# A change to a kernel

A Trainium2 kernel in raw Bass. Each change is traced through the code before it is run; then its result is given, and at the end why.

## The inputs

From the reference program:

~~~python
kernel_name = 'mk_xattn_ffn_d1_seqx_r4_aa7a8a'
~~~

The reference program's inputs, by name, type and shape:

~~~text
x: float32 [4, 512, 512]
ctx_2048: float32 [4, 512, 512]
L0_xattn_ln_w: float32 [512]
L0_xattn_ln_b: float32 [512]
L0_xattn_wq: float32 [2048, 512]
L0_xattn_wq_scale: float32 []
L0_xattn_q_in_scale: float32 [512]
L0_xattn_wqx: float32 [2048, 512]
L0_xattn_wqx_scale: float32 []
L0_xattn_qx_in_scale: float32 [512]
L0_xattn_wk: float32 [1024, 512]
L0_xattn_wk_scale: float32 []
L0_xattn_k_in_scale: float32 [512]
L0_xattn_wv: float32 [1024, 512]
L0_xattn_wv_scale: float32 []
L0_xattn_v_in_scale: float32 [512]
L0_xattn_w_kv_x: float32 [2048, 512]
L0_xattn_qln_w: float32 [128]
L0_xattn_qln_b: float32 [128]
L0_xattn_kln_w: float32 [128]
L0_xattn_kln_b: float32 [128]
L0_xattn_qxln_w: float32 [128]
L0_xattn_qxln_b: float32 [128]
L0_xattn_kxln_w: float32 [128]
L0_xattn_kxln_b: float32 [128]
L0_xattn_wproj: float32 [512, 4096]
L0_xattn_proj_w_scale: float32 []
L0_xattn_proj_in_scale: float32 []
L0_xattn_proj_smooth: float32 [4096]
L0_ffn_wq_gate: int32 [1408, 512]
L0_ffn_s_gate: float32 [1408]
L0_ffn_wq_up: int32 [1408, 512]
L0_ffn_s_up: float32 [1408]
L0_ffn_wq_down: int32 [512, 1408]
L0_ffn_s_down: float32 [512]
~~~

## The kernel

This version passes the check below. Parts that the changes do not touch are left out, as marked.

~~~python
from contextlib import ExitStack
import numpy as np
import concourse.bass as bass
from concourse import mybir
F32 = mybir.dt.float32
BF16 = mybir.dt.bfloat16
I16 = mybir.dt.int16
I32 = mybir.dt.int32
ALU = mybir.AluOpType
ACT = mybir.ActivationFunctionType
AX_X = mybir.AxisListType.X
P = 128
B, T, DM = 4, 512, 512
NTOK = B * T
G, D = 8, 128
HPG = 2
NH = G * HPG
CH = DM // P
TT = T // P
HID = 1408
HC = HID // P
SETS = 4
GW = 8 * D
HEADS = 2 * HPG
UNITS = HEADS * TT
TILES = 2 * TT
EPS = 1e-5
FP8_MAX = 448.0
EXPONENT = 0x7F80
MIN_BINADE = 2.0 ** -6
KEEP4 = 24.0
FREE = 1
W_FREE = 2
Z_FREE = 2 * 2
COLS = {}
# ... lines 36 to 39 left out
NCOLS = sum(n for _, n in COLS.values())
def block_kernel(nc, x, ctx_t, w_group, w_proj, w_gate, w_up, w_down, cols, s_down, out):
    x_tiles = x.rearrange("(b t p) d -> b p t d", b=B, p=P)
# ... lines 43 to 45 left out
    heads_dram = nc.dram_tensor("quantised_heads", (B, G, P, HEADS * T), BF16, kind="Internal").ap()
    stack = ExitStack()
    with stack:
        def sb(name, shape, dt):
            return stack.enter_context(nc.sbuf_tensor(name, shape, dt))
        def psum(name):
            return stack.enter_context(nc.psum_tensor(name, [P, 512], F32))
        def sem(name):
            return stack.enter_context(nc.semaphore(name))
# ... lines 55 to 62 left out
        pscale = sb("pscale", [P, 1], F32)
# ... lines 64 to 78 left out
            def __init__(self, region):
                self.region, self.at = region, 0
            def __call__(self, shape, dt):
                n = int(np.prod(shape)) * (2 if dt in (F32, I32) else 1)
                v = self.region[:, self.at:self.at + n]
                self.at += n
                if dt != BF16:
                    v = v.bitcast(dt)
                if len(shape) == 1:
                    return v
                names = "abcde"[:len(shape)]
                return v.rearrange(f"p ({' '.join(names)}) -> p {' '.join(names)}",
                                   **{k: s for k, s in zip(names[1:], shape[1:])})
        def c_(name, i=0, n=1):
            at = COLS[name][0] + i
            return col[:, at:at + n]
        carve = Carve(wide)
        xq = carve([SETS, CH, NTOK], BF16)
        ctx_hi = carve([CH, NTOK], BF16)
        ctx_lo = carve([CH, NTOK], BF16)
        PART, PAR = CH * GW, 2 * CH * GW
        w_bf = carve([2 * PAR], BF16)
        carve = Carve(wide)
        wp = carve([G * HEADS, DM], BF16)
        wgu = carve([CH, 2 * HID], BF16)
        wd = carve([HC, DM], BF16)
        stage = carve([2, 4096], F32)
        h_hi = carve([HC, T], BF16)
        h_lo = carve([HC, T], BF16)
        zt_hi = carve([CH, T], BF16)
        zt_lo = carve([CH, T], BF16)
        carve = Carve(stage.rearrange("p a b -> p (a b)").bitcast(BF16))
        silu = carve([2, T], F32)
        hid = carve([2, T], F32)
        scaled = carve([2, DM], F32)
        carve = Carve(local)
        x_in = carve([2, TT, DM], F32)
        z1 = carve([TT, DM], F32)
        z2 = carve([TT, DM], F32)
        y4 = carve([2, SETS * T], BF16)
        mag4 = carve([SETS * T], BF16)
        sum4 = carve([SETS * T], BF16)
        ctx_raw = carve([NTOK], F32)
# ... lines 122 to 124 left out
        carve = Carve(local)
# ... lines 126 to 129 left out
        pt_hi = carve([2, TT, T], BF16)
        pt_lo = carve([2, TT, T], BF16)
        heads = carve([HEADS, T], BF16)
        y = carve([2, T], BF16)
        mag = carve([T], BF16)
        summed = carve([T], BF16)
        sq = carve([3 * D], F32)
        qn = carve([2, 3 * D], F32)
        qk_full = carve([3 * D], F32)
        p_exp = carve([2, T], F32)
        p_norm = carve([2, T], F32)
        carve = Carve(local)
        heads_in = carve([G, HEADS, T], BF16)
        x1 = carve([2 * TT * DM], F32)
        x_res = carve([TT, DM], F32)
        z3 = carve([TT, DM], F32)
        y_out = carve([2, DM], F32)
        sdown = carve([DM], F32)
        ps_s = [psum(f"ps_s{i}") for i in range(2)]
        ps_pt = [psum(f"ps_pt{i}") for i in range(2)]
        ps_pj = [psum(f"ps_pj{i}") for i in range(2)]
        ps_qt = psum("ps_qt")
        ps_o = psum("ps_o")
        ps_up = [ps_qt, ps_o]
        def raw(c):
            return w_raw[:, bass.ds((c % 2) * GW, GW)]
        waited_act = sem("waited_act")
        waited_dve = sem("waited_dve")
        cols_in = sem("cols_in")
        ident_zero = sem("ident_zero")
        ones_set = sem("ones_set")
        const_ready = sem("const_ready")
        scales_ready = sem("scales_ready")
        x_loaded = sem("x_loaded")
        ctx_loaded = sem("ctx_loaded")
        ctx_hi_done = sem("ctx_hi_done")
        ctx_lo_done = sem("ctx_lo_done")
# ... lines 167 to 187 left out
        qn_done = sem("qn_done")
        qt_done = sem("qt_done")
        full_done = sem("full_done")
# ... lines 191 to 202 left out
        heads_stored = sem("heads_stored")
        stage_loaded = [sem(f"stage_loaded{i}") for i in range(2)]
        stage_done = sem("stage_done")
        sdown_in = sem("sdown_in")
        heads_back = sem("heads_back")
        x_back = sem("x_back")
        pj_done = sem("pj_done")
# ... lines 210 to 213 left out
        gate_done = sem("gate_done")
        up_done = sem("up_done")
        silu_done = sem("silu_done")
        hid_done = sem("hid_done")
        hhi_done = sem("hhi_done")
        hlo_done = sem("hlo_done")
        down_done = sem("down_done")
        scaled_done = sem("scaled_done")
        out_ready = sem("out_ready")
        out_stored = [sem(f"out_stored{i}") for i in range(2)]
        LN_STEPS = 2 * TT
        QUANT_STEPS = 4
        N_STAGE, PROJ_PIECES, GATE_UP_PIECES = 10, 4, 4
        SLOTS = B * UNITS
        GROUP_TILES = B * TILES
        GROUP_HEADS = B * HEADS
        MAX_LAG, EXP_LAG, SUM_LAG, NORM_LAG = 1, 1, 2, 2
        TURN_LAG, HI_LAG, LO_LAG = 3, 4, 4
        PV_LAG, Y_LAG, QUANT_LAG, STORE_LAG = 6, 9, 10, 11
        SQ_LAG, VAR_LAG, QN_LAG = 1, 1, 2
        QT_LAG, QK_LAG, REST_LAG = 5, 6, 6
        PREP_FIRST, PREP_STEP = 4, 10
        SUMS_LAG, CENTRE_LAG, SCALE_LAG, W_HI_LAG, W_LO_LAG = 2, 2, 3, 4, 5
        TAIL = 4 + STORE_LAG
        STAGE_SLOTS = [SLOTS - UNITS + 2 + 3 * n for n in range(PROJ_PIECES)]
        CONVERT_LAG = 6
        def slots(last):
            return range(SLOTS + (TAIL if last else 0))
        def unit_at(slot, lag, first):
            u = slot - lag
            return [u] if u < SLOTS and (u >= 0 or not first) else []
        def head_at(slot, lag, first):
            u = slot - lag - (TT - 1)
            return [u // TT] if u % TT == 0 and u < SLOTS and (u >= 0 or not first) else []
        def tile_at(slot, lag, first, last):
            k, odd = divmod(slot - lag - 1, 2)
            n = GROUP_TILES - TILES if last else GROUP_TILES
            return [k] if not odd and k < n and (k >= 0 or not first) else []
        def prep_at(slot, lag, last):
            return [c for c in range(CH) if PREP_FIRST + PREP_STEP * c + lag == slot and not last]
        def tile_place(k):
            return (k // TILES + 1) % 2, k % TILES
        def stage_pieces(wp_d, wg_d, wu_d, wd_d):
            pieces = []
            wp_v = wp_d.rearrange("(f p) n -> p f n", p=P)
            for i in range(4):
                pieces.append((wp_v[:, 8 * i:8 * i + 8], wp[:, 8 * i:8 * i + 8], 0.0))
            for k, src in enumerate((wg_d, wu_d)):
                v = src.rearrange("(c p) n -> p c n", p=P)
                for i in range(2):
                    pieces.append((v[:, 2 * i:2 * i + 2], wgu[:, 2 * i:2 * i + 2, k * HID:(k + 1) * HID], -128.0))
            v = wd_d.rearrange("(c p) n -> p c n", p=P)
            pieces.append((v[:, 0:6], wd[:, 0:6], -128.0))
            pieces.append((v[:, 6:HC], wd[:, 6:HC], -128.0))
            return pieces
        block = stack.enter_context(nc.Block())
        @block.sync
        def _(sp):
            for first in (x_loaded, w_loaded, heads_stored, *out_stored):
                sp.sem_inc(first, 16 * FREE)
            sp.dma_start(col[:], cols).then_inc(cols_in, 16)
            def load_x(b):
                sp.wait_ge(x_loaded, 16 * (b + FREE))
                sp.wait_ge(ln_z, 2 * b - 3 + Z_FREE)
                x_dst = local[:, bass.ds((b % 2) * (2 * TT * DM), 2 * TT * DM)].bitcast(F32)
                sp.dma_start(x_dst.rearrange("p (t d) -> p t d", t=TT),
                             x_tiles[bass.ds(b, 1)].rearrange("o p t d -> (o p) t d")).then_inc(x_loaded, 16)
            def load_chunks(b):
                sp.wait_ge(w_loaded, 16 * (b + FREE))
                sp.wait_ge(w_ready, b - 1 + W_FREE)
                sp.dma_start(raw(b), wg_chunks[0, bass.ds(b, 1)].rearrange("o p n -> (o p) n")).then_inc(w_loaded, 16)
                sp.wait_ge(ctx_lo_done, b + FREE)
                sp.dma_start(ctx_raw[:], ctx_chunks[bass.ds(b, 1)].rearrange("o p t -> (o p) t")).then_inc(ctx_loaded, 16)
            load_x(0)
# ... lines 288 to 291 left out
            def stage_load(n):
                src, dst, _ = pieces[n]
                if n >= 2:
                    sp.wait_ge(stage_done, n - 1)
                rows, width = src.shape[1], src.shape[2]
                view = stage[:, n % 2, 0:rows * width].bitcast(src.dtype)
                sp.dma_start(view.rearrange("p (r w) -> p r w", w=width), src).then_inc(stage_loaded[n % 2], 16)
            pieces = stage_pieces(w_proj, w_gate, w_up, w_down)
            def group(g, first, last):
                for slot in slots(last):
                    for c in prep_at(slot, -PREP_FIRST, last):
                        sp.wait_ge(w_loaded, 16 * (CH * g + CH + c + FREE))
                        sp.wait_ge(w_ready, CH * g + CH + c - 1 + W_FREE)
                        src = wg_chunks[bass.ds(g + 1, 1), c].rearrange("o p n -> (o p) n")
                        sp.dma_start(raw(c), src).then_inc(w_loaded, 16)
                    for H in head_at(slot, STORE_LAG, first):
                        if H % HEADS == HEADS - 1:
                            sp.wait_ge(heads_done, GROUP_HEADS * g + H + 1)
                            dst = heads_dram[H // HEADS % B, bass.ds(g + H // GROUP_HEADS, 1)]
                            sp.dma_start(dst.rearrange("o p n -> (o p) n"), heads.rearrange("p h t -> p (h t)"))\
                                .then_inc(heads_stored, 16)
                    if last and slot in STAGE_SLOTS:
                        if slot == STAGE_SLOTS[0]:
                            sp.wait_ge(proj_done, GROUP_TILES * G)
                        stage_load(STAGE_SLOTS.index(slot))
            group(0, True, False)
            with sp.Fori(1, G - 1) as g:
                group(g, False, False)
            group(G - 1, False, True)
            sp.wait_ge(heads_done, B * HEADS * G)
            sp.dma_start(sdown[:], s_down).then_inc(sdown_in, 16)
            sp.wait_ge(heads_stored, 16 * (B * G + FREE))
            sp.dma_start(heads_in.rearrange("p g h t -> p g (h t)"),
                         heads_dram[0].rearrange("g p n -> p g n")).then_inc(heads_back, 16)
            sp.dma_start(x_res[:], x_tiles[0]).then_inc(x_back, 16)
            for n in range(PROJ_PIECES, N_STAGE):
                stage_load(n)
            def store(b, tt):
                sp.wait_ge(out_ready, TT * b + tt + 1)
                dst = out_tiles[b, tt] if isinstance(b, int) else out_tiles[bass.ds(b, 1), tt].rearrange("o p d -> (o p) d")
                sp.dma_start(dst, y_out[:, tt % 2]).then_inc(out_stored[tt % 2], 16)
            with sp.Fori(1, B) as b:
                sp.wait_ge(pj_done, TT * b)
                sp.dma_start(heads_in.rearrange("p g h t -> p g (h t)"),
                             heads_dram[bass.ds(b, 1)].rearrange("o g p n -> p (o g) n")).then_inc(heads_back, 16)
                sp.wait_ge(x1_done, TT * b)
                sp.dma_start(x_res[:], x_tiles[bass.ds(b, 1)].rearrange("o p t d -> (o p) t d")).then_inc(x_back, 16)
                for tt in range(TT):
                    store(b - 1, tt)
            for tt in range(TT):
                store(B - 1, tt)
            for stored in out_stored:
                sp.wait_ge(stored, 16 * (B * TT // 2 + FREE))
        @block.tensor
        def _(pe):
            mm, tr = nc.tensor.matmul, nc.tensor.transpose
            pe.wait_ge(const_ready, 1)
            with pe.Fori(0, B) as b:
                pe.wait_ge(ln_z, 2 * b + 2 + Z_FREE)
                for c in range(CH):
# ... lines 352 to 355 left out
                    last.then_inc(zt_done, 1)
            def w_at(par, part, c, at, n):
                start = part * PART + c * GW + at
                return w_bf[:, bass.ds(par * PAR, PAR)][:, start:start + n]
            def project(b, i, half, par, t):
                c0 = i % TT
                tok = slice(b * T + c0 * P, b * T + (c0 + 1) * P)
                dst = ps_pj[i % 2]
                if half == 0 and not (isinstance(t, int) and t < 2):
                    pe.wait_ge(qn_done, t - 1)
                cross = i >= TT
                jobs = []
                if not cross:
                    jobs.append((0, 256, [(xq[:, 0, c, tok], c, part) for c in range(CH) for part in range(2)]))
                    jobs.append((256, 128, [(xq[:, 2, c, tok], c, part) for c in range(CH) for part in range(2)]))
                    jobs.append((384, 128, [(xq[:, 3, c, tok], c, part) for c in range(CH) for part in range(2)]))
                else:
                    jobs.append((0, 256, [(xq[:, 1, c, tok], c, part) for c in range(CH) for part in range(2)]))
                    jobs.append((256, 256, [(ctx_hi[:, c, tok], c, part) for c in range(CH) for part in range(2)] +
                                           [(ctx_lo[:, c, tok], c, 0) for c in range(CH)]))
                for at, n, terms in (jobs[:1] if half == 0 else jobs[1:]):
                    for k, (lhs, c, part) in enumerate(terms):
                        last = mm(dst[:, at:at + n], lhs, w_at(par, part, c, cross * 512 + at, n),
                                  start=(k == 0), stop=(k == len(terms) - 1))
                if half == 1:
                    last.then_inc(proj_done, 1)
            def turn_qk(i, t):
                pe.wait_ge(qn_done, t + 1)
                pe.wait_ge(full_done, t)
                for h in range(3):
                    last = tr(ps_qt[:, h * D:(h + 1) * D], qn[:, i % 2, h * D:(h + 1) * D], ident[:])
                last.then_inc(qt_done, 1)
            pe.wait_ge(w_ready, CH + W_FREE)
            pe.wait_ge(xq_done, B * CH)
            pe.wait_ge(ctx_lo_done, CH + FREE)
            for i in range(TILES):
                for half in range(2):
                    project(0, i, half, 0, i)
                if i >= 1:
                    turn_qk(i - 1, i - 1)
            turn_qk(TILES - 1, TILES - 1)
            def group(g, first, last):
                for slot in slots(last):
                    for u in unit_at(slot, PV_LAG + TT - 1, first):
                        H, tc = u // TT, u % TT
                        b, head = H // HEADS, H % HEADS
                        cross = head // HPG
                        if tc == 0:
                            pe.wait_ge(ptlo_done, SLOTS * g + TT * (H + 1))
                            pe.wait_ge(y_done, GROUP_HEADS * g + H + FREE)
                        vh, vl = v_hi[:, b % 2, cross, tc], v_lo[:, b % 2, cross, tc]
                        ph, pl = pt_hi[:, H % 2, tc], pt_lo[:, H % 2, tc]
                        mm(ps_o[:], vh, ph, start=(tc == 0), stop=False)
                        mm(ps_o[:], vh, pl, start=False, stop=False)
                        last_mm = mm(ps_o[:], vl, ph, start=False, stop=(tc == TT - 1))
                        if tc == TT - 1:
                            last_mm.then_inc(pv_done, 1)
                    for k in tile_at(slot, QT_LAG, first, last):
                        turn_qk(tile_place(k)[1], GROUP_TILES * g + TILES + k)
                    k, half = slot // 2, slot % 2
                    if k < (GROUP_TILES - TILES if last else GROUP_TILES):
                        b, i = k // TILES, k % TILES
                        if k == GROUP_TILES - TILES and half == 0:
                            pe.wait_ge(w_ready, CH * g + 2 * CH + W_FREE)
                        project((b + 1) % B, i, half, (g + 1) % 2 if b == B - 1 else g % 2, GROUP_TILES * g + TILES + k)
                    for u in unit_at(slot, 0, first):
                        b, head, qt = u // UNITS, u // TT % HEADS, u % TT
                        cross, hh = head // HPG, head % HPG
                        if u % (UNITS // 2) == 0:
                            pe.wait_ge(qklo_done, TILES * (B * g + b) + TT * (1 + cross))
                        if not first or u >= 2:
                            pe.wait_ge(exp_done, SLOTS * g + u - 1)
                        qs = slice(qt * P, (qt + 1) * P)
                        q_h, q_l = qk_hi[:, b % 2, cross, hh, qs], qk_lo[:, b % 2, cross, hh, qs]
                        k_h, k_l = qk_hi[:, b % 2, cross, 2], qk_lo[:, b % 2, cross, 2]
                        mm(ps_s[u % 2][:], q_h, k_h, start=True, stop=False)
                        mm(ps_s[u % 2][:], q_h, k_l, start=False, stop=False)
                        mm(ps_s[u % 2][:], q_l, k_h, start=False, stop=True).then_inc(s_done, 1)
                    for u in unit_at(slot, TURN_LAG, first):
                        pe.wait_ge(norm_done, SLOTS * g + u + 1)
                        if not first or u >= 2:
                            pe.wait_ge(ptlo_done, SLOTS * g + u - 1)
                        for tc in range(TT):
                            last_tr = tr(ps_pt[u % 2][:, tc * P:(tc + 1) * P], p_norm[:, u % 2, tc * P:(tc + 1) * P],
                                         ident[:])
                        last_tr.then_inc(pt_done, 1)
            group(0, True, False)
            with pe.Fori(1, G - 1) as g:
                group(g, False, False)
            group(G - 1, False, True)
            def out_projection(b):
                pe.wait_ge(heads_back, 16 * (b + 1))
                for tt in range(TT):
                    if tt >= 2:
                        pe.wait_ge(x1_done, TT * b + tt - 1)
                    for f in range(G * HEADS):
                        last = mm(ps_s[tt % 2][:], heads_in[:, f // HEADS, f % HEADS, tt * P:(tt + 1) * P], wp[:, f],
                                  start=(f == 0), stop=(f == G * HEADS - 1))
                    last.then_inc(pj_done, 1)
            def turn_z(b):
                pe.wait_ge(ln_z, 2 * B + b + 1 + Z_FREE)
                for tt in range(TT):
                    if tt >= 2:
                        pe.wait_ge(ztlo_done, TT * b + tt - 1)
                    for c in range(CH):
                        last = tr(ps_pt[tt % 2][:, c * P:(c + 1) * P], z3[:, tt, c * P:(c + 1) * P], ident[:])
                    last.then_inc(z3t_done, 1)
            def gate_up(b):
                pe.wait_ge(ztlo_done, TT * (b + 1))
                for m in range(HC):
                    for k, bank, signal in ((0, ps_pj[m % 2], gate_done), (1, ps_up[m % 2], up_done)):
                        if m >= 2:
                            pe.wait_ge(hid_done, HC * b + m - 1)
                        for c in range(CH):
                            w = wgu[:, c, k * HID + m * P:k * HID + (m + 1) * P]
                            mm(bank[:], w, zt_hi[:, c], start=(c == 0), stop=False)
                            last = mm(bank[:], w, zt_lo[:, c], start=False, stop=(c == CH - 1))
                        last.then_inc(signal, 1)
            def down(b, overlapped):
                pe.wait_ge(hlo_done, HC * (b + 1))
                for tt in range(TT):
                    if tt >= 2:
                        pe.wait_ge(scaled_done, TT * b + tt - 1)
                    elif overlapped:
                        pe.wait_ge(x1_done, TT * (b + 1) + tt + 3)
                    for m in range(HC):
                        ts = slice(tt * P, (tt + 1) * P)
                        mm(ps_s[tt % 2][:], h_hi[:, m, ts], wd[:, m], start=(m == 0), stop=False)
                        last = mm(ps_s[tt % 2][:], h_lo[:, m, ts], wd[:, m], start=False, stop=(m == HC - 1))
                    last.then_inc(down_done, 1)
            pe.wait_ge(stage_done, PROJ_PIECES)
            out_projection(0)
            turn_z(0)
            pe.wait_ge(stage_done, N_STAGE)
            gate_up(0)
            with pe.Fori(1, B) as b:
                out_projection(b)
                down(b - 1, True)
                turn_z(b)
                gate_up(b)
            down(B - 1, False)
        @block.scalar
        def _(act):
            a = nc.scalar.activation
            act.sem_inc(y_done, FREE)
            def weight_hi(par, c, count):
                act.wait_ge(w_scaled, count)
                act.sem_inc(waited_act, 1)
                a(w_bf[:, bass.ds(par * PAR + c * GW, GW)], raw(c), ACT.Copy).then_inc(w_hi_done, 1)
# ... lines 505 to 522 left out
            def squares(i, t):
                act.wait_ge(proj_done, t + 1)
                act.wait_ge(red_done, t)
                a(sq[:], ps_pj[i % 2][:, 0:3 * D], ACT.Square).then_inc(sq_done, 1)
            def v_part(b, i, t):
                a(v_hi[:, b % 2, i // TT, i % TT], ps_pj[i % 2][:, 3 * D:4 * D], ACT.Copy).then_inc(vhi_done, 1)
            def qk_part(b, i, t):
                act.wait_ge(qt_done, t + 1)
                act.wait_ge(qklo_done, t)
                cross, ts = i // TT, slice((i % TT) * P, (i % TT + 1) * P)
                w, bias = qscaled[:, 2 * cross:2 * cross + 1], qscaled[:, 2 * cross + 1:2 * cross + 2]
                kw, kb = ("kxln_w", "kxln_b") if cross else ("kln_w", "kln_b")
                q_in, k_in = ps_qt[:, 0:2 * D], ps_qt[:, 2 * D:3 * D]
                a(qk_hi[:, b % 2, cross, 0:2, ts], q_in.rearrange("p (h t) -> p h t", h=2), ACT.Identity, bias=bias, scale=w)
                a(qk_hi[:, b % 2, cross, 2, ts], k_in, ACT.Identity, bias=c_(kb), scale=c_(kw))
                a(qk_full[:, 0:2 * D], q_in, ACT.Identity, bias=bias, scale=w)
                a(qk_full[:, 2 * D:3 * D], k_in, ACT.Identity, bias=c_(kb), scale=c_(kw)).then_inc(full_done, 1)
            act.wait_ge(xq_done, B * CH)
            for i in range(TILES):
# ... lines 542 to 546 left out
            def convert(n):
                src, dst, offset = stage_pieces(w_proj, w_gate, w_up, w_down)[n]
                act.wait_ge(stage_loaded[n % 2], 16 * (n // 2 + 1))
                rows, width = src.shape[1], src.shape[2]
                raw = stage[:, n % 2, 0:rows * width].bitcast(src.dtype).rearrange("p (r w) -> p r w", w=width)
                a(dst, raw, ACT.Copy, bias=offset).then_inc(stage_done, 1)
            def group(g, first, last):
                for slot in slots(last):
                    for k in tile_at(slot, SQ_LAG, first, last):
                        b, i = tile_place(k)
                        t = GROUP_TILES * g + TILES + k
                        squares(i, t)
                        v_part(b, i, t)
                    for u in unit_at(slot, HI_LAG, first):
                        H, qt = u // TT, u % TT
                        act.wait_ge(pt_done, SLOTS * g + u + 1)
                        if qt == 0 and (not first or H >= 2):
                            act.wait_ge(pv_done, GROUP_HEADS * g + H - 1)
                        a(pt_hi[:, H % 2, :, qt * P:(qt + 1) * P], ps_pt[u % 2].rearrange("p (c t) -> p c t", c=TT),
                          ACT.Copy).then_inc(pthi_done, 1)
                    for k in tile_at(slot, QK_LAG, first, last):
                        qk_part(*tile_place(k), GROUP_TILES * g + TILES + k)
                    for H in head_at(slot, Y_LAG, first):
                        act.wait_ge(pv_done, GROUP_HEADS * g + H + 1)
                        if not first or H >= 2:
                            act.wait_ge(heads_done, GROUP_HEADS * g + H - 1)
                        act.sem_inc(waited_act, 1)
                        column = HEADS * (g + H // GROUP_HEADS) + H % HEADS
                        a(y[:, H % 2], ps_o[:], ACT.Copy, scale=rsmooth[:, bass.ds(column, 1)]).then_inc(y_done, 1)
                    for c in prep_at(slot, W_HI_LAG, last):
                        weight_hi((g + 1) % 2, c, CH * g + CH + c + 1)
                    for u in unit_at(slot, EXP_LAG, first):
                        act.wait_ge(max_done, SLOTS * g + u + 1)
                        if not first or u >= 2:
                            act.wait_ge(norm_done, SLOTS * g + u - 1)
                        a(p_exp[:, u % 2], ps_s[u % 2][:], ACT.Exp, bias=neg_max[:, u % 4:u % 4 + 1],
                          accum_out=p_sum[:, u % 4:u % 4 + 1]).then_inc(exp_done, 1)
                    if last and slot - CONVERT_LAG in STAGE_SLOTS:
                        convert(STAGE_SLOTS.index(slot - CONVERT_LAG))
# ... lines 586 to 591 left out
            def finish(b):
# ... lines 593 to 596 left out
                def h_part(m):
                    act.wait_ge(hid_done, HC * b + m + 1)
                    a(h_hi[:, m], hid[:, m % 2], ACT.Copy).then_inc(hhi_done, 1)
                for m in range(HC):
                    act.wait_ge(gate_done, HC * b + m + 1)
                    if m >= 2:
                        act.wait_ge(hid_done, HC * b + m - 1)
                    a(silu[:, m % 2], ps_pj[m % 2][:], ACT.Silu, scale=c_("s_gate", m)).then_inc(silu_done, 1)
                    if m >= 1:
                        h_part(m - 1)
# ... lines 607 to 610 left out
        def _(pool):
# ... lines 612 to 617 left out
            def spread_cols(v):
                return v.unsqueeze(2).to_broadcast([P, 8, D])
            def by_head(c):
                return raw(c).rearrange("p (k d) -> p k d", k=8)
            def weight_centre(c, count):
                pool.wait_ge(w_step, 2 * count)
                tt_(by_head(c), by_head(c), spread_cols(w_mean[:]), ALU.subtract).then_inc(w_centred, 1)
            def weight_scale(c, count):
                pool.wait_ge(w_centred, count)
                tt_(by_head(c), by_head(c), spread_cols(wscale[:, bass.ds(8 * c, 8)]), ALU.mult).then_inc(w_scaled, 1)
            def power(n):
                pool.wait_ge(ln_var, n + 1)
                tt_(rstd[:], spread[:], minus_half[:, 0:TT], ALU.pow).then_inc(ln_rstd, 1)
# ... lines 631 to 634 left out
            def prepare_weights(b):
                weight_centre(b, b + 1)
                weight_scale(b, b + 1)
            def rests(b):
                pool.wait_ge(w_hi_done, b + 1)
                tt_(w_bf[:, bass.ds(b * GW + PART, GW)], raw(b), w_bf[:, bass.ds(b * GW, GW)], ALU.subtract)\
                    .then_inc(w_ready, 1)
                pool.wait_ge(ctx_hi_done, b + 1)
                tt_(ctx_lo[:, bass.ds(b, 1)].rearrange("p o t -> p (o t)"), ctx_raw[:],
                    ctx_hi[:, bass.ds(b, 1)].rearrange("p o t -> p (o t)"), ALU.subtract).then_inc(ctx_lo_done, 1)
# ... lines 645 to 651 left out
            def head_power(i, t):
                pool.wait_ge(var_done, t + 1)
                tt_(head_rstd[:, i % 2, 0:3], head_var[:, i % 2, 0:3], minus_half[:, 0:3], ALU.pow).then_inc(rstd_done, 1)
            def qk_rest(b, i, t):
                pool.wait_ge(full_done, t + 1)
                cross, ts = i // TT, slice((i % TT) * P, (i % TT + 1) * P)
                tt_(qk_lo[:, b % 2, cross, :, ts], qk_full[:].rearrange("p (h t) -> p h t", h=3),
                    qk_hi[:, b % 2, cross, :, ts], ALU.subtract).then_inc(qklo_done, 1)
# ... lines 660 to 664 left out
            def group(g, first, last):
                for slot in slots(last):
                    for c in prep_at(slot, CENTRE_LAG, last):
                        weight_centre(c, CH * g + CH + c + 1)
                    for c in prep_at(slot, SCALE_LAG, last):
                        weight_scale(c, CH * g + CH + c + 1)
                    for k in tile_at(slot, VAR_LAG, first, last):
                        head_power(tile_place(k)[1], GROUP_TILES * g + TILES + k)
                    for u in unit_at(slot, NORM_LAG, first):
                        pool.wait_ge(rsum_done, SLOTS * g + u + 1)
                        if not first or u >= 2:
                            pool.wait_ge(pt_done, SLOTS * g + u - 1)
                        tt_(p_norm[:, u % 2], p_exp[:, u % 2], r_sum[:, u % 4:u % 4 + 1].to_broadcast([P, T]), ALU.mult)\
                            .then_inc(norm_done, 1)
                    for k in tile_at(slot, REST_LAG, first, last):
                        qk_rest(*tile_place(k), GROUP_TILES * g + TILES + k)
# ... lines 681 to 684 left out
            with pool.Fori(0, B) as b:
                power(2 * B + b)
                for m in range(HC):
                    pool.wait_ge(hhi_done, HC * b + m + 1)
                    tt_(h_lo[:, m], hid[:, m % 2], h_hi[:, m], ALU.subtract).then_inc(hlo_done, 1)
        @block.vector
        def _(dve):
# ... lines 692 to 716 left out
            def weight_sums(c, count):
                dve.wait_ge(w_loaded, 16 * (count + FREE))
                v.tensor_reduce(w_sum[:], raw(c).rearrange("p (k d) -> p k d", k=8), AX_X, ALU.add).then_inc(w_step, 1)
                dve.wait_ge(w_step, 2 * count - 1)
                v.tensor_tensor(w_mean[:], w_sum[:], centre[:], ALU.mult).then_inc(w_step, 1)
            def weight_lo(par, c, count):
                dve.wait_ge(w_hi_done, count)
                hi = w_bf[:, bass.ds(par * PAR + c * GW, GW)]
                lo = w_bf[:, bass.ds(par * PAR + c * GW + PART, GW)]
                v.tensor_tensor(lo, raw(c), hi, ALU.subtract).then_inc(w_ready, 1)
            def ln_stats(src):
                for tt in range(TT):
                    v.bn_stats(stats[:, tt], src(tt)).then_inc(ln_step, 1)
            def ln_variance(n):
                dve.wait_ge(ln_step, LN_STEPS * n + TT)
                dve.sem_inc(waited_dve, 1)
                for tt in range(TT):
                    v.bn_aggr(moments[:, tt], stats[:, tt]).then_inc(ln_step, 1)
                dve.wait_ge(ln_step, LN_STEPS * (n + 1))
                v.tensor_scalar(spread[:], moments[:, :, 1], EPS, None, ALU.add).then_inc(ln_var, 1)
            def ln_apply(n, src, dst):
                dve.wait_ge(ln_rstd, n + 1)
                for tt in range(TT):
                    last = v.tensor_scalar(dst[:, tt], src(tt), moments[:, tt, 0:1], rstd[:, tt:tt + 1],
                                           ALU.subtract, ALU.mult)
                last.then_inc(ln_z, 1)
            def layer_norm(n, src, dst):
                ln_stats(src)
                ln_variance(n)
                ln_apply(n, src, dst)
            def quantise(n, dst, val, magnitude, total, signal, free=None):
                at = QUANT_STEPS * n
                v.tensor_scalar(val, val, FP8_MAX, -FP8_MAX, ALU.min, ALU.max).then_inc(quant_step, 1)
                dve.wait_ge(quant_step, at + 1)
                v.tensor_scalar(magnitude.bitcast(I16), val.bitcast(I16), EXPONENT, None, ALU.bitwise_and)\
                    .then_inc(quant_step, 1)
                dve.wait_ge(quant_step, at + 2)
                v.tensor_scalar(magnitude, magnitude, MIN_BINADE, KEEP4, ALU.max, ALU.mult).then_inc(quant_step, 1)
                dve.wait_ge(quant_step, at + 3)
                v.tensor_tensor(total, val, magnitude, ALU.add).then_inc(quant_step, 1)
                dve.wait_ge(quant_step, at + 4)
                if free:
                    free()
# ... lines 760 to 764 left out
            def x_at(b):
                xb = local[:, bass.ds((b % 2) * (2 * TT * DM), 2 * TT * DM)].bitcast(F32)
                return lambda tt: xb[:, tt * DM:(tt + 1) * DM]
            def z1_at(tt):
                return z1[:, tt]
            def quantise_chunk(b, c):
                dve.wait_ge(y4_done, CH * b + c + 1)
                quantise(CH * b + c, xq[:, :, c, bass.ds(b * T, T)], y4[:, c % 2], mag4, sum4, xq_done)
            dve.wait_ge(x_loaded, 16 * (1 + FREE))
            layer_norm(0, x_at(0), z1)
            dve.wait_ge(ln_z, 1 + Z_FREE)
            layer_norm(1, z1_at, z2)
            with dve.Fori(0, B - 1) as b:
                weight_sums(b, b + 1)
                n = 2 * b + 2
                dve.wait_ge(x_loaded, 16 * (b + 2 + FREE))
                dve.sem_inc(waited_dve, 1)
                ln_stats(x_at(b + 1))
# ... lines 783 to 797 left out
            def head_variance(i, t):
                dve.wait_ge(sq_done, t + 1)
                v.tensor_reduce(sq_sum[:, i % 2, 0:3], sq[:].rearrange("p (h d) -> p h d", h=3), AX_X, ALU.add)\
                    .then_inc(red_done, 1)
                dve.wait_ge(red_done, t + 1)
                v.tensor_scalar(head_var[:, i % 2, 0:3], sq_sum[:, i % 2, 0:3], 1.0 / D, EPS, ALU.mult, ALU.add)\
                    .then_inc(var_done, 1)
            def v_rest(b, i, t):
                dve.wait_ge(vhi_done, t + 1)
                v.tensor_tensor(v_lo[:, b % 2, i // TT, i % TT], ps_pj[i % 2][:, 3 * D:4 * D],
                                v_hi[:, b % 2, i // TT, i % TT], ALU.subtract).then_inc(vlo_done, 1)
            def head_norm(i, t):
                dve.wait_ge(rstd_done, t + 1)
                if not isinstance(t, int) or t >= 2:
                    dve.wait_ge(qt_done, t - 1)
                v.tensor_tensor(qn[:, i % 2].rearrange("p (h d) -> p h d", h=3),
                                ps_pj[i % 2][:, 0:3 * D].rearrange("p (h d) -> p h d", h=3),
                                head_rstd[:, i % 2, 0:3].unsqueeze(2).to_broadcast([P, 3, D]), ALU.mult)\
                    .then_inc(qn_done, 1)
            for i in range(TILES):
                head_variance(i, i)
                v_rest(0, i, i)
                head_norm(i, i)
            def group(g, first, last):
                for slot in slots(last):
                    for c in prep_at(slot, SUMS_LAG, last):
                        weight_sums(c, CH * g + CH + c + 1)
                    for u in unit_at(slot, MAX_LAG, first):
                        dve.wait_ge(s_done, SLOTS * g + u + 1)
                        v.tensor_reduce(neg_max[:, u % 4:u % 4 + 1], ps_s[u % 2][:], AX_X, ALU.max, negate=True)\
                            .then_inc(max_done, 1)
                    for H in head_at(slot, QUANT_LAG, first):
                        head = H % HEADS
                        dve.wait_ge(y_done, GROUP_HEADS * g + H + 1 + FREE)
                        def stored():
                            if head == 0:
                                dve.wait_ge(heads_stored, 16 * (B * g + H // HEADS + FREE))
                        quantise(B * CH + GROUP_HEADS * g + H, heads[:, head], y[:, H % 2], mag, summed, heads_done, stored)
                    for u in unit_at(slot, SUM_LAG, first):
                        dve.wait_ge(exp_done, SLOTS * g + u + 1)
                        v.reciprocal(r_sum[:, u % 4:u % 4 + 1], p_sum[:, u % 4:u % 4 + 1]).then_inc(rsum_done, 1)
                    for c in prep_at(slot, W_LO_LAG, last):
                        weight_lo((g + 1) % 2, c, CH * g + CH + c + 1)
                    for k in tile_at(slot, QN_LAG, first, last):
                        head_norm(tile_place(k)[1], GROUP_TILES * g + TILES + k)
                    for k in tile_at(slot, VAR_LAG, first, last):
                        head_variance(tile_place(k)[1], GROUP_TILES * g + TILES + k)
                    for u in unit_at(slot, LO_LAG, first):
                        H, qt = u // TT, u % TT
                        dve.wait_ge(pthi_done, SLOTS * g + u + 1)
                        dst = slice(qt * P, (qt + 1) * P)
                        v.tensor_tensor(pt_lo[:, H % 2, :, dst], ps_pt[u % 2].rearrange("p (c t) -> p c t", c=TT),
                                        pt_hi[:, H % 2, :, dst], ALU.subtract).then_inc(ptlo_done, 1)
                    for k in tile_at(slot, VAR_LAG, first, last):
                        v_rest(*tile_place(k), GROUP_TILES * g + TILES + k)
            group(0, True, False)
            with dve.Fori(1, G - 1) as g:
                group(g, False, False)
            group(G - 1, False, True)
            def x1_at(b, tt):
                if isinstance(b, int):
                    at = (b % 2) * TT * DM + tt * DM
                    return x1[:, at:at + DM]
                return x1[:, bass.ds((b % 2) * (TT * DM) + tt * DM, DM)]
            def residual(b):
                dve.wait_ge(x_back, 16 * (b + 1))
                for tt in range(TT):
                    dve.wait_ge(pj_done, TT * b + tt + 1)
                    v.scalar_tensor_tensor(x1_at(b, tt), ps_s[tt % 2][:], pscale[:, 0:1], x_res[:, tt], ALU.mult, ALU.add)\
                        .then_inc(x1_done, 1)
                dve.wait_ge(x1_done, TT * (b + 1))
                dve.sem_inc(waited_dve, 1)
                layer_norm(2 * B + b, lambda tt: x1_at(b, tt), z3)
            def output(b):
                for tt in range(TT):
                    dve.wait_ge(down_done, TT * b + tt + 1)
                    v.tensor_tensor(scaled[:, tt % 2], ps_s[tt % 2][:], sdown[:], ALU.mult).then_inc(scaled_done, 1)
                    dve.wait_ge(scaled_done, TT * b + tt + 1)
                    dve.wait_ge(out_stored[tt % 2], 16 * (TT // 2 * b + tt // 2 + FREE))
                    v.tensor_tensor(y_out[:, tt % 2], scaled[:, tt % 2], x1_at(b, tt), ALU.add).then_inc(out_ready, 1)
            def hidden(b):
                for tt in range(TT):
                    dve.wait_ge(zthi_done, TT * b + tt + 1)
                    dst = slice(tt * P, (tt + 1) * P)
                    v.tensor_tensor(zt_lo[:, :, dst], ps_pt[tt % 2].rearrange("p (c t) -> p c t", c=CH), zt_hi[:, :, dst],
                                    ALU.subtract).then_inc(ztlo_done, 1)
                for m in range(HC):
                    dve.wait_ge(silu_done, HC * b + m + 1)
                    dve.wait_ge(up_done, HC * b + m + 1)
                    if m >= 2:
                        dve.wait_ge(hlo_done, HC * b + m - 1)
                    v.scalar_tensor_tensor(hid[:, m % 2], ps_up[m % 2][:], c_("s_up", m), silu[:, m % 2],
                                           ALU.mult, ALU.mult).then_inc(hid_done, 1)
            dve.wait_ge(sdown_in, 16)
            residual(0)
            hidden(0)
            with dve.Fori(1, B) as b:
                residual(b)
                output(b - 1)
                hidden(b)
            output(B - 1)
def kernel(**inputs):
    import concourse.bacc as bacc
    from concourse.bass_utils import run_bass_kernel_spmd
    a = {k: np.asarray(v) for k, v in inputs.items()}
    xa = {k[len("L0_xattn_"):]: v for k, v in a.items() if k.startswith("L0_xattn_")}
    ff = {k[len("L0_ffn_"):]: v for k, v in a.items() if k.startswith("L0_ffn_")}
    def per_group(w, n):
        return w.reshape(G, n, DM).transpose(0, 2, 1)
    kvx = xa["w_kv_x"]
    w_group = np.concatenate([per_group(xa["wq"], 256), per_group(xa["wk"], 128), per_group(xa["wv"], 128),
                              per_group(xa["wqx"], 256), per_group(kvx[:G * D], 128), per_group(kvx[G * D:], 128)], axis=2)
    order = [f for g in range(G) for f in (2 * g, 2 * g + 1, NH + 2 * g, NH + 2 * g + 1)]
    w_proj = xa["wproj"].T.reshape(2 * NH, D, DM)[order].reshape(2 * NH * D, DM)
    smooth = xa["proj_smooth"].reshape(2 * NH, D)[order]
    def column(v):
        return np.broadcast_to(v.reshape(1, 1), (P, 1))
    def chunked(v):
        return v.reshape(-1, P).T
# ... lines 917 to 937 left out
    args = [nc.dram_tensor(n, v.shape, mybir.dt.from_np(v.dtype), kind="ExternalInput").ap() for n, v in arrays.items()]
    out = nc.dram_tensor("out", (NTOK, DM), F32, kind="ExternalOutput").ap()
# ... lines 940 to 943 left out
~~~

## The check

Each version is built for the chip and then run in the instruction-level simulator with its race detector on. The run must end, and the outputs must be finite and agree with the reference within bounds. A version can fail by a data race, a semaphore race, a deadlock, NaN or inf, wrong values, a read of memory that it has not written, or a refusal by the build. The simulator fills memory that was never written with NaN and refuses most reads of bytes that still belong to an earlier tile.

## Change 1, to the kernel above

~~~diff
--- before.py
+++ after.py
@@ -102,11 +102,9 @@
         wp = carve([G * HEADS, DM], BF16)
         wgu = carve([CH, 2 * HID], BF16)
         wd = carve([HC, DM], BF16)
-        stage = carve([2, 4096], F32)
-        h_hi = carve([HC, T], BF16)
-        h_lo = carve([HC, T], BF16)
-        zt_hi = carve([CH, T], BF16)
-        zt_lo = carve([CH, T], BF16)
+        heads_in = carve([G, HEADS, T], BF16)
+        x_res = carve([TT, DM], F32)
+        stage = carve([2, 2 * HID], F32)
         carve = Carve(stage.rearrange("p a b -> p (a b)").bitcast(BF16))
         silu = carve([2, T], F32)
         hid = carve([2, T], F32)
@@ -139,18 +137,21 @@
         p_exp = carve([2, T], F32)
         p_norm = carve([2, T], F32)
         carve = Carve(local)
-        heads_in = carve([G, HEADS, T], BF16)
         x1 = carve([2 * TT * DM], F32)
-        x_res = carve([TT, DM], F32)
         z3 = carve([TT, DM], F32)
         y_out = carve([2, DM], F32)
         sdown = carve([DM], F32)
+        h_hi = carve([HC, T], BF16)
+        h_lo = carve([HC, T], BF16)
+        zt_hi = carve([CH, T], BF16)
+        zt_lo = carve([CH, T], BF16)
         ps_s = [psum(f"ps_s{i}") for i in range(2)]
         ps_pt = [psum(f"ps_pt{i}") for i in range(2)]
         ps_pj = [psum(f"ps_pj{i}") for i in range(2)]
         ps_qt = psum("ps_qt")
         ps_o = psum("ps_o")
         ps_up = [ps_qt, ps_o]
+        EARLY_BANKS = [*ps_pj, ps_qt]
         def raw(c):
             return w_raw[:, bass.ds((c % 2) * GW, GW)]
         waited_act = sem("waited_act")
@@ -223,7 +224,9 @@
         out_stored = [sem(f"out_stored{i}") for i in range(2)]
         LN_STEPS = 2 * TT
         QUANT_STEPS = 4
-        N_STAGE, PROJ_PIECES, GATE_UP_PIECES = 10, 4, 4
+        ROWS = 2 * HID // DM
+        PROJ_PIECES = -(-G * HEADS // ROWS)
+        N_STAGE = PROJ_PIECES + 2 * CH // 2 + -(-HC // ROWS)
         SLOTS = B * UNITS
         GROUP_TILES = B * TILES
         GROUP_HEADS = B * HEADS
@@ -235,8 +238,11 @@
         PREP_FIRST, PREP_STEP = 4, 10
         SUMS_LAG, CENTRE_LAG, SCALE_LAG, W_HI_LAG, W_LO_LAG = 2, 2, 3, 4, 5
         TAIL = 4 + STORE_LAG
-        STAGE_SLOTS = [SLOTS - UNITS + 2 + 3 * n for n in range(PROJ_PIECES)]
-        CONVERT_LAG = 6
+        STAGE_SLOTS = [SLOTS - UNITS + 2 + 2 * n for n in range(PROJ_PIECES)]
+        CONVERT_LAG = 2
+        HEADS_SLOT = STAGE_SLOTS[1]
+        EARLY_TILES, EARLY_FIRST = 3, SLOTS - 4
+        EARLY_STEP = -(-EARLY_TILES * G * HEADS // (SLOTS + TAIL - EARLY_FIRST))
         def slots(last):
             return range(SLOTS + (TAIL if last else 0))
         def unit_at(slot, lag, first):
@@ -255,16 +261,18 @@
             return (k // TILES + 1) % 2, k % TILES
         def stage_pieces(wp_d, wg_d, wu_d, wd_d):
             pieces = []
-            wp_v = wp_d.rearrange("(f p) n -> p f n", p=P)
-            for i in range(4):
-                pieces.append((wp_v[:, 8 * i:8 * i + 8], wp[:, 8 * i:8 * i + 8], 0.0))
+            v = wp_d.rearrange("(f p) n -> p f n", p=P)
+            for r in range(0, G * HEADS, ROWS):
+                rows = slice(r, min(r + ROWS, G * HEADS))
+                pieces.append((v[:, rows], wp[:, rows], 0.0))
             for k, src in enumerate((wg_d, wu_d)):
                 v = src.rearrange("(c p) n -> p c n", p=P)
-                for i in range(2):
-                    pieces.append((v[:, 2 * i:2 * i + 2], wgu[:, 2 * i:2 * i + 2, k * HID:(k + 1) * HID], -128.0))
+                for i in range(0, CH, 2):
+                    pieces.append((v[:, i:i + 2], wgu[:, i:i + 2, k * HID:(k + 1) * HID], -128.0))
             v = wd_d.rearrange("(c p) n -> p c n", p=P)
-            pieces.append((v[:, 0:6], wd[:, 0:6], -128.0))
-            pieces.append((v[:, 6:HC], wd[:, 6:HC], -128.0))
+            for r in range(0, HC, ROWS):
+                rows = slice(r, min(r + ROWS, HC))
+                pieces.append((v[:, rows], wd[:, rows], -128.0))
             return pieces
         block = stack.enter_context(nc.Block())
         @block.sync
@@ -314,22 +322,24 @@
                         if slot == STAGE_SLOTS[0]:
                             sp.wait_ge(proj_done, GROUP_TILES * G)
                         stage_load(STAGE_SLOTS.index(slot))
+                    if last and slot == HEADS_SLOT:
+                        sp.wait_ge(heads_stored, 16 * (B * (G - 1) + 1 + FREE))
+                        sp.dma_start(heads_in.rearrange("p g h t -> p g (h t)"),
+                                     heads_dram[0].rearrange("g p n -> p g n")).then_inc(heads_back, 16)
+                        sp.dma_start(x_res[:], x_tiles[0]).then_inc(x_back, 16)
             group(0, True, False)
             with sp.Fori(1, G - 1) as g:
                 group(g, False, False)
             group(G - 1, False, True)
             sp.wait_ge(heads_done, B * HEADS * G)
             sp.dma_start(sdown[:], s_down).then_inc(sdown_in, 16)
-            sp.wait_ge(heads_stored, 16 * (B * G + FREE))
-            sp.dma_start(heads_in.rearrange("p g h t -> p g (h t)"),
-                         heads_dram[0].rearrange("g p n -> p g n")).then_inc(heads_back, 16)
-            sp.dma_start(x_res[:], x_tiles[0]).then_inc(x_back, 16)
             for n in range(PROJ_PIECES, N_STAGE):
                 stage_load(n)
             def store(b, tt):
                 sp.wait_ge(out_ready, TT * b + tt + 1)
                 dst = out_tiles[b, tt] if isinstance(b, int) else out_tiles[bass.ds(b, 1), tt].rearrange("o p d -> (o p) d")
                 sp.dma_start(dst, y_out[:, tt % 2]).then_inc(out_stored[tt % 2], 16)
+            sp.wait_ge(heads_stored, 16 * (B * G + FREE))
             with sp.Fori(1, B) as b:
                 sp.wait_ge(pj_done, TT * b)
                 sp.dma_start(heads_in.rearrange("p g h t -> p g (h t)"),
@@ -379,6 +389,11 @@
                                   start=(k == 0), stop=(k == len(terms) - 1))
                 if half == 1:
                     last.then_inc(proj_done, 1)
+            def out_matmul(bank, tt, f):
+                last = mm(bank[:], heads_in[:, f // HEADS, f % HEADS, tt * P:(tt + 1) * P], wp[:, f],
+                          start=(f == 0), stop=(f == G * HEADS - 1))
+                if f == G * HEADS - 1:
+                    last.then_inc(pj_done, 1)
             def turn_qk(i, t):
                 pe.wait_ge(qn_done, t + 1)
                 pe.wait_ge(full_done, t)
@@ -418,6 +433,15 @@
                         if k == GROUP_TILES - TILES and half == 0:
                             pe.wait_ge(w_ready, CH * g + 2 * CH + W_FREE)
                         project((b + 1) % B, i, half, (g + 1) % 2 if b == B - 1 else g % 2, GROUP_TILES * g + TILES + k)
+                    if last and slot >= EARLY_FIRST:
+                        if slot == EARLY_FIRST:
+                            pe.wait_ge(stage_done, PROJ_PIECES)
+                            pe.wait_ge(heads_back, 16)
+                            pe.wait_ge(full_done, GROUP_TILES * G)
+                            pe.wait_ge(qn_done, GROUP_TILES * G)
+                        at = EARLY_STEP * (slot - EARLY_FIRST)
+                        for n in range(at, min(at + EARLY_STEP, EARLY_TILES * G * HEADS)):
+                            out_matmul(EARLY_BANKS[n // (G * HEADS)], n // (G * HEADS), n % (G * HEADS))
                     for u in unit_at(slot, 0, first):
                         b, head, qt = u // UNITS, u // TT % HEADS, u % TT
                         cross, hh = head // HPG, head % HPG
@@ -449,9 +473,7 @@
                     if tt >= 2:
                         pe.wait_ge(x1_done, TT * b + tt - 1)
                     for f in range(G * HEADS):
-                        last = mm(ps_s[tt % 2][:], heads_in[:, f // HEADS, f % HEADS, tt * P:(tt + 1) * P], wp[:, f],
-                                  start=(f == 0), stop=(f == G * HEADS - 1))
-                    last.then_inc(pj_done, 1)
+                        out_matmul(ps_s[tt % 2], tt, f)
             def turn_z(b):
                 pe.wait_ge(ln_z, 2 * B + b + 1 + Z_FREE)
                 for tt in range(TT):
@@ -483,8 +505,9 @@
                         mm(ps_s[tt % 2][:], h_hi[:, m, ts], wd[:, m], start=(m == 0), stop=False)
                         last = mm(ps_s[tt % 2][:], h_lo[:, m, ts], wd[:, m], start=False, stop=(m == HC - 1))
                     last.then_inc(down_done, 1)
-            pe.wait_ge(stage_done, PROJ_PIECES)
-            out_projection(0)
+            for tt in range(EARLY_TILES, TT):
+                for f in range(G * HEADS):
+                    out_matmul(ps_s[tt % 2], tt, f)
             turn_z(0)
             pe.wait_ge(stage_done, N_STAGE)
             gate_up(0)
@@ -859,16 +882,17 @@
                     at = (b % 2) * TT * DM + tt * DM
                     return x1[:, at:at + DM]
                 return x1[:, bass.ds((b % 2) * (TT * DM) + tt * DM, DM)]
-            def residual(b):
+            def residual(b, banks):
                 dve.wait_ge(x_back, 16 * (b + 1))
                 for tt in range(TT):
                     dve.wait_ge(pj_done, TT * b + tt + 1)
-                    v.scalar_tensor_tensor(x1_at(b, tt), ps_s[tt % 2][:], pscale[:, 0:1], x_res[:, tt], ALU.mult, ALU.add)\
+                    v.scalar_tensor_tensor(x1_at(b, tt), banks[tt][:], pscale[:, 0:1], x_res[:, tt], ALU.mult, ALU.add)\
                         .then_inc(x1_done, 1)
                 dve.wait_ge(x1_done, TT * (b + 1))
                 dve.sem_inc(waited_dve, 1)
                 layer_norm(2 * B + b, lambda tt: x1_at(b, tt), z3)
             def output(b):
+                dve.wait_ge(sdown_in, 16)
                 for tt in range(TT):
                     dve.wait_ge(down_done, TT * b + tt + 1)
                     v.tensor_tensor(scaled[:, tt % 2], ps_s[tt % 2][:], sdown[:], ALU.mult).then_inc(scaled_done, 1)
@@ -888,11 +912,10 @@
                         dve.wait_ge(hlo_done, HC * b + m - 1)
                     v.scalar_tensor_tensor(hid[:, m % 2], ps_up[m % 2][:], c_("s_up", m), silu[:, m % 2],
                                            ALU.mult, ALU.mult).then_inc(hid_done, 1)
-            dve.wait_ge(sdown_in, 16)
-            residual(0)
+            residual(0, [*EARLY_BANKS, ps_s[EARLY_TILES % 2]])
             hidden(0)
             with dve.Fori(1, B) as b:
-                residual(b)
+                residual(b, ps_s * 2)
                 output(b - 1)
                 hidden(b)
             output(B - 1)
~~~

### Trace

1. The diff, hunk by hunk:
   - Wide region: `heads_in` and `x_res` move in, `stage` shrinks to [2, 2816] F32, and `h_hi/h_lo/zt_hi/zt_lo` leave.
   - Local region: `heads_in` and `x_res` leave, and the h and zt tiles enter. `EARLY_BANKS` = ps_pj[0], ps_pj[1], ps_qt.
   - Constants: `ROWS`, `PROJ_PIECES`, `N_STAGE`, `STAGE_SLOTS`, `CONVERT_LAG`, `HEADS_SLOT` and the EARLY names.
   - `stage_pieces`: pieces of ROWS rows.
   - SP: the first `heads_in` and `x_res` loads move into the last group at `HEADS_SLOT`. The final `heads_stored` wait moves behind the stage loads.
   - PE: `out_matmul`; an early block in the last group with four waits (`stage_done`, `heads_back`, `full_done`, `qn_done`); `out_projection(0)` is replaced by tile 3 alone.
   - DVE: `residual(b, banks)`; the `sdown_in` wait moves into `output`.

2. Constants by hand.
   - SLOTS = 64, TAIL = 15, so the last group runs slots 0..78.
   - ROWS = 2816//512 = 5. PROJ_PIECES = ceil(32/5) = 7. N_STAGE = 7+4+3 = 14, and `stage_pieces` builds 7+2+2+3 = 14, so they agree.
   - `STAGE_SLOTS` = 50, 52, 54, 56, 58, 60, 62. Converts come at slots 52, 54, 56, 58, 60, 62, 64. `HEADS_SLOT` = 52.
   - `EARLY_FIRST` = 60. `EARLY_STEP` = ceil(96/19) = 6, so 16 slots (60..75) cover all 96 matmuls.

3. Space, in bf16 elements of a partition. The wide carve is 16384+11264+5632+16384+4096+11264 = 65024, the same total as before (16384+11264+5632+16384+5632+5632+2048+2048 = 65024). The local third carve falls from 35840 to 30720. The largest piece is 2×1408 = 2816, exactly one stage half. No overflow.

4. Does the new stage or `heads_in` overwrite projection operands that are still read? `heads_in` at 33280..49664 covers ctx_hi but for its first 512 elements, ctx_lo and 512 elements of `w_bf`; stage lies in `w_bf`. SP executes `sp.wait_ge(proj_done, GROUP_TILES * G)` = 256 at slot 50. Projections count 8 + 7×32 + 24 = 256, so every projection has finished. Slot 52 follows on the same sequencer, so both loads are covered.

5. Is `heads_dram[0]` complete when it is read at slot 52? The wait is 16×(28+1+1) = 480, meaning 29 stores beyond the initial credit; the 29th is b=0 of group 7. The 30th store (slot 42) waits on `heads_done` for H=7, which lies behind the DVE's `stored()` wait for 480 at H=4. Store 30 therefore cannot fill store 29's count. This load is sound.

6. The early block on PE. At slot 60 it executes `pe.wait_ge(stage_done, PROJ_PIECES)`, so seven converts must be complete. The block stands after `project` and before `for u in unit_at(slot, 0, first)` and the `TURN_LAG` transposes. While PE is held there, scores of unit 60 and transposes of unit 57 (60−3) are not issued. Can ScalarE complete seven converts without them?

7. ScalarE in the last group, g = 7, with `stage_done` raised only by `convert`:
   - Slot 52: convert(0). Slot 54: convert(1). Slots 56, 58, 60: convert(2), (3), (4).
   - Slot 60 needs HI of unit 56 (transposed at PE slot 59) and exp of unit 59 (scores at PE slot 59). Both are available, so `stage_done` reaches 5.
   - Slot 61: HI_LAG = 4 gives u = 57, with `act.wait_ge(pt_done, SLOTS * g + u + 1)` = 448+58 = 506. The 506th increment is the transpose of unit 57, which PE issues at the end of slot 60, after the held block.
   - convert(5) stands at slot 62 and convert(6) at slot 64, both behind that wait in the same instruction stream.

8. Could anything else supply the missing counts? `pt_done` is raised only by PE's `last_tr.then_inc(pt_done, 1)`. Even past that wait, exp of u = 60 at slot 61 waits `max_done` 509. That needs DVE's max at slot 61, which waits `s_done` 509, raised by PE's scores of unit 60, also behind the block. SP's initial increments cover `x_loaded`, `w_loaded`, `heads_stored` and `out_stored`, not `stage_done`. The printed `group` on ScalarE holds every convert of the seven projection pieces, in program order. So PE waits for 7 with the count at 5, and ScalarE waits for PE. The cycle closes on every schedule.

9. Does SP contribute? Load 5 is at slot 60 and needs `stage_done` 4. Load 6 at slot 62 needs 5. The store at slot 58 needs H=11, whose quantise at DVE slot 57 precedes all this. SP can issue all seven loads, so the cycle is only PE and ScalarE. The other PE waits in the block (`heads_back` 16, `full_done` 256, `qn_done` 256) can be met: tile work ends by about slot 54.

10. Remaining places. Early banks: ps_pj and ps_qt are free once `qn_done` and `full_done` reach 256. `v_rest` also reads ps_pj; for the last tile it follows `head_norm`'s neighbours at DVE slot 48, while `head_norm` runs at slot 49, so the `qn_done` increment is later in the queue.

11. A second concern: h_lo now sits at local 20992..26624. The indices of the four left-out carves suggest v (2×2048) and qk (2×6144), which put `heads` at 24576..26624, under h_lo chunks 7..10. The last heads store is awaited only by SP, after the stage loads are issued. GpSimd writes h_lo through `stage_done` 14 and the gate matmuls, and no printed wait ties those writes to that store's completion. The Trainium skill says a later descriptor's completion implies earlier reads finished only within one queue of one DMA engine. This is a possible race, but it lies after the held slot.

12. Weighing: the cycle of steps 6 to 8 is certain and comes first, at slot 60 of group 7. The overlap of step 11 is only possible and would come later. The forecast is a run that stops with PE waiting on `stage_done` 7 and ScalarE on `pt_done` 506.

Verdict before the run: it deadlocks (chance of passing: 4 in 100).

### Result

The version deadlocked.

~~~text
DeadlockException: Deadlock detected!
simulate(): machine quiescent with 11 timeline(s) still parked — deadlock:
  Core 0: PE waits for ACT, ACT waits for PE.
  The program has branches, so an instruction said to be still to come may never run.
  Core 0: PE is stuck at I-6353 (EventSemaphore, just before kernel.py:393): stage_done (Sem150) is 5 and must be >= 7. ACT I-9951 (Activation, kernel.py:575) would add 1, but comes 6 instructions after I-9941, where ACT is stuck; 8 more instructions would add to it.
  Core 0: ACT is stuck at I-9941 (Activation, kernel.py:588): pt_done (Sem141) is 505 and must be >= 506. PE I-6370 (Matmult, kernel.py:463) would add 1, but comes 15 instructions after I-6353, where PE is stuck; 6 more instructions would add to it.
  Core 0: SP is stuck at I-257 (DMACopy, kernel.py:319): heads_done (Sem146) is 124 and must be >= 128. DVE I-14846 (TensorTensor, kernel.py:787) would add 1, but comes 6 instructions after I-14835, where DVE is stuck; 3 more instructions would add to it.
  Core 0: DVE i
~~~

## Trying a fix

Steps 6 to 8 found this: `stage_done` 5 against 7 is the PE wait at slot 60, and `pt_done` 505 against 506 is ACT's unit 57. `EARLY_FIRST` must not precede the last convert's slot, 62 + 2 = 64. Step 11's unordered `heads` read is mended too.

~~~diff
--- before.py
+++ after.py
@@ -242,5 +242,5 @@
         CONVERT_LAG = 2
         HEADS_SLOT = STAGE_SLOTS[1]
-        EARLY_TILES, EARLY_FIRST = 3, SLOTS - 4
+        EARLY_TILES, EARLY_FIRST = 3, STAGE_SLOTS[-1] + CONVERT_LAG
         EARLY_STEP = -(-EARLY_TILES * G * HEADS // (SLOTS + TAIL - EARLY_FIRST))
         def slots(last):
@@ -334,4 +334,5 @@
             sp.wait_ge(heads_done, B * HEADS * G)
             sp.dma_start(sdown[:], s_down).then_inc(sdown_in, 16)
+            sp.wait_ge(heads_stored, 16 * (B * G + FREE))
             for n in range(PROJ_PIECES, N_STAGE):
                 stage_load(n)
@@ -340,5 +341,4 @@
                 dst = out_tiles[b, tt] if isinstance(b, int) else out_tiles[bass.ds(b, 1), tt].rearrange("o p d -> (o p) d")
                 sp.dma_start(dst, y_out[:, tt % 2]).then_inc(out_stored[tt % 2], 16)
-            sp.wait_ge(heads_stored, 16 * (B * G + FREE))
             with sp.Fori(1, B) as b:
                 sp.wait_ge(pj_done, TT * b)
~~~

At slot 64 PE has issued score 63, transpose 60 and head 13's PV, all that ACT needs for convert(6). `EARLY_STEP` becomes ceil(96/15) = 7, so slots 64..77 hold all 96 matmuls. The moved `heads_stored` wait orders the last store before the loads that gate `h_lo`, and its store is already issued, so it adds no cycle. The remaining risk is a left-out line or another local overlap that the deadlock hid. Chance of passing: 86 in 100.

The patched version passed the check.

The run confirms that the cycle is gone; it was not repeated on a chip. `EARLY_FIRST` cures the fault and gives up the early matmuls of slots 60 to 63. "Step 11's unordered `heads` read" overstates: step 11 calls it only possible, on a guess at left-out carves. The moved `heads_stored` wait restores the old order, likely more than needed, holding stage loads 7 to 13 for the last store; no run tested it alone.

## Why change 1 failed

The deciding rule comes from the code: each engine's stream blocks at its wait, so nothing behind it can be issued. The original kernel had the same `stage_done` wait after the whole last group, which protected it. A chip would hang too; the Trainium skill's hang-debugging page names an unsatisfiable set of semaphore waits as a cause.

The trace in hindsight. The forecast was right. Step 7 decided it, with step 8 excluding any other supplier.

Step 9's claim that SP gets through its loads is confirmed: SP is stuck at the last heads store, past slot 62.

Step 11 rests on left-out carves and is not what failed. The patched version keeps that layout but adds a completion wait, so its pass does not settle the doubt. The code has a likely closing without that wait: stage loads 7 to 13 follow the last heads store on SP's queue, and `stage_done` 14 needs them. With 128 partitions on both sides, each should use all 16 engines, and within one queue of one engine a later packet's write comes after an earlier packet's read.

To carry over. When a wait is moved earlier in an engine's stream, find the increments that the wait needs to reach its count, and check that none of them stands behind a wait that needs, directly or through another engine, work the moved wait now holds back.
